# Start-up schedule of the ViT tower kernel: the order of weight preparation, table building and first-tile work on PE, ACT, Pool and DVE

A Trainium2 kernel in raw Bass, reviewed for correctness before it was run.

## The reference

~~~python
import numpy as np
import jax
import jax.numpy as jnp
def _softmax(x, axis=-1):
    return jax.nn.softmax(x, axis=axis)
def _gelu(x):
    return jax.nn.gelu(x, approximate=True)
def _silu(x):
    return jax.nn.silu(x)
def _sigmoid(x):
    return jax.nn.sigmoid(x)
def _layernorm(x, axis=-1, eps=1e-05):
    m = jnp.mean(x, axis=axis, keepdims=True)
    v = jnp.var(x, axis=axis, keepdims=True)
    return (x - m) / jnp.sqrt(v + eps)
def _scatter_add(tgt, idx, src, axis=0):
    return tgt.at[idx].add(src)
def _segment_sum(src, seg, n):
    return jax.ops.segment_sum(src, seg, n)
kernel_name = 'mk_vit_tower_d1_tok_img4096_r4_1325e6'
def setup_inputs(seed: int=0):
    np.random.seed(seed)
    _w = jnp.asarray
    def _rec_inputs():
        import jax
        import jax.numpy as jnp
        _rk = jax.random.key(seed)
        x = -0.0064186 + 0.999588 * jax.random.normal(jax.random.fold_in(_rk, 1), (16, 128, 64, 2), jnp.float32)
        return x
    x = _rec_inputs()
    def _L0_tok_setup():
        import jax, jax.numpy as jnp
        import numpy as np
        import math
        H, N, C, L_VAL = (128, 64, 1, 1024)
        EPS = 1e-07
        def _reciprocal(x, epsilon):
            xc = jnp.conj(x)
            return xc / (x * xc + epsilon)
        key = jax.random.key(seed)
        k1, k2, k3 = jax.random.split(key, 3)
        log_dt = math.log(0.001) + jax.random.uniform(k1, (H,), dtype=jnp.float32) * (math.log(0.1) - math.log(0.001))
        log_dt = jnp.tile(log_dt[:, None], (1, 2))
        lam_im = jax.random.normal(k2, (N,), dtype=jnp.float32)
        Lambda = jnp.stack([-0.5 * jnp.ones((N,), jnp.float32), lam_im], axis=-1)
        W = jax.random.normal(k3, (C, H, N, 2), dtype=jnp.float32)
        return {'log_dt': log_dt, 'Lambda': Lambda, 'W': W, 'L': L_VAL}
    _L0_tok_all = _L0_tok_setup()
    _L0_tok_in = {k: v for k, v in _L0_tok_all.items() if k in ('log_dt', 'Lambda')}
    del _L0_tok_all
    def _L0_attn_setup():
        import jax, jax.numpy as jnp
        import numpy as np
        BLOCK_H = 32
        BLOCK_W = 32
        N_FEAT = 1024
        K_FEAT = 1024
        key = jax.random.key(seed)
        k1, k2, k3 = jax.random.split(key, 3)
        data = jax.random.normal(k1, (4, 256, K_FEAT), dtype=jnp.float32)
        weight = jax.random.normal(k2, (N_FEAT, K_FEAT), dtype=jnp.float32) * 0.02
        nb, kb = (N_FEAT // BLOCK_H, K_FEAT // BLOCK_W)
        block_pattern = jax.random.randint(k3, (nb, kb), 0, 2, dtype=jnp.int32)
        mask = jnp.repeat(jnp.repeat(block_pattern, BLOCK_H, axis=0), BLOCK_W, axis=1)
        return {'data': data, 'weight': weight, 'mask': mask}
    _L0_attn_all = _L0_attn_setup()
    _L0_attn_in = {k: v for k, v in _L0_attn_all.items() if k in ('weight', 'mask')}
    del _L0_attn_all
    def _L0_ffn_setup():
        import jax, jax.numpy as jnp
        import numpy as np
        def sparsemax(z):
            E = z.shape[-1]
            z_sorted = -jnp.sort(-z, axis=-1)
            z_cum = jnp.cumsum(z_sorted, axis=-1)
            k = jnp.arange(1, E + 1, dtype=z.dtype)
            support = 1.0 + k * z_sorted > z_cum
            k_z = jnp.sum(support, axis=-1, keepdims=True)
            tau_sum = jnp.take_along_axis(z_cum, k_z.astype(jnp.int32) - 1, axis=-1)
            tau = (tau_sum - 1.0) / k_z.astype(z.dtype)
            return jnp.maximum(z - tau, 0.0)
        key = jax.random.key(seed)
        ks = jax.random.split(key, 6)
        B, S, D_IN, D_OUT, E, R = (8, 512, 1024, 1024, 8, 16)
        x = jax.random.normal(ks[0], (B, S, D_IN), dtype=jnp.float32)
        W_base = jax.random.normal(ks[1], (D_OUT, D_IN), dtype=jnp.float32) * D_IN ** (-0.5)
        b_base = jax.random.normal(ks[2], (D_OUT,), dtype=jnp.float32) * 0.01
        W_router = jax.random.normal(ks[3], (E, D_IN), dtype=jnp.float32) * D_IN ** (-0.5)
        b_router = jnp.zeros((E,), dtype=jnp.float32)
        lora_A = jax.random.normal(ks[4], (E, D_IN, R), dtype=jnp.float32) * D_IN ** (-0.5)
        lora_B = jnp.zeros((E, R, D_OUT), dtype=jnp.float32)
        return {'x': x, 'W_base': W_base, 'b_base': b_base, 'W_router': W_router, 'b_router': b_router, 'lora_A': lora_A, 'lora_B': lora_B}
    _L0_ffn_all = _L0_ffn_setup()
    _L0_ffn_in = {k: v for k, v in _L0_ffn_all.items() if k in ('W_base', 'b_base', 'W_router', 'b_router', 'lora_A', 'lora_B')}
    del _L0_ffn_all
    return {'x': x, 'L0_tok_log_dt': _L0_tok_in['log_dt'], 'L0_tok_Lambda': _L0_tok_in['Lambda'], 'L0_attn_weight': _L0_attn_in['weight'], 'L0_attn_mask': _L0_attn_in['mask'], 'L0_ffn_W_base': _L0_ffn_in['W_base'], 'L0_ffn_b_base': _L0_ffn_in['b_base'], 'L0_ffn_W_router': _L0_ffn_in['W_router'], 'L0_ffn_b_router': _L0_ffn_in['b_router'], 'L0_ffn_lora_A': _L0_ffn_in['lora_A'], 'L0_ffn_lora_B': _L0_ffn_in['lora_B']}
def reference(x, L0_tok_log_dt, L0_tok_Lambda, L0_attn_weight, L0_attn_mask, L0_ffn_W_base, L0_ffn_b_base, L0_ffn_W_router, L0_ffn_b_router, L0_ffn_lora_A, L0_ffn_lora_B):
    import jax
    import jax.numpy as jnp
    def _L0_tok_ref(log_dt, Lambda, W, L):
        import jax, jax.numpy as jnp
        import numpy as np
        import math
        H, N, C, L_VAL = (128, 64, 1, 1024)
        EPS = 1e-07
        def _reciprocal(x, epsilon):
            xc = jnp.conj(x)
            return xc / (x * xc + epsilon)
        Lam = Lambda[:, 0] + 1j * Lambda[:, 1]
        Wc = W[..., 0] + 1j * W[..., 1]
        dt = jnp.exp(log_dt)
        dt_Lambda = dt[:, None, 0] * Lambda[None, :, 0] + 1j * (dt[:, None, 1] * Lambda[None, :, 1])
        pos = jnp.arange(L, dtype=jnp.float32)
        gt0 = (Lam.real > 0).astype(dt_Lambda.real.dtype)
        P_max = jax.lax.stop_gradient(dt_Lambda * (gt0 * (L - 1)))
        dt_Lambda_neg = dt_Lambda * (1 - 2 * gt0)
        num = jnp.exp(dt_Lambda_neg) - 1
        den = jnp.exp(dt_Lambda_neg * L) - 1
        Wc = Wc * num * _reciprocal(den * Lam, EPS)
        P = dt_Lambda[..., None] * pos - P_max[..., None]
        K = jnp.einsum('chn,hnl->chl', Wc, jnp.exp(P))
        return K.real.astype(jnp.float32)
    def _L0_attn_ref(data, weight, mask):
        import jax, jax.numpy as jnp
        import numpy as np
        BLOCK_H = 32
        BLOCK_W = 32
        N_FEAT = 1024
        K_FEAT = 1024
        N, K = weight.shape
        nb, kb = (N // BLOCK_H, K // BLOCK_W)
        block_mask = mask.reshape(nb, BLOCK_H, kb, BLOCK_W).astype(jnp.float32).sum(axis=(1, 3)) > 0
        elem_mask = jnp.repeat(jnp.repeat(block_mask, BLOCK_H, axis=0), BLOCK_W, axis=1)
        w_masked = weight * elem_mask.astype(weight.dtype)
        out = jnp.einsum('bsk,nk->bsn', data, w_masked)
        return out
    def _L0_ffn_ref(x, W_base, b_base, W_router, b_router, lora_A, lora_B):
        import jax, jax.numpy as jnp
        import numpy as np
        def sparsemax(z):
            E = z.shape[-1]
            z_sorted = -jnp.sort(-z, axis=-1)
            z_cum = jnp.cumsum(z_sorted, axis=-1)
            k = jnp.arange(1, E + 1, dtype=z.dtype)
            support = 1.0 + k * z_sorted > z_cum
            k_z = jnp.sum(support, axis=-1, keepdims=True)
            tau_sum = jnp.take_along_axis(z_cum, k_z.astype(jnp.int32) - 1, axis=-1)
            tau = (tau_sum - 1.0) / k_z.astype(z.dtype)
            return jnp.maximum(z - tau, 0.0)
        base_out = jnp.einsum('bsd,od->bso', x, W_base) + b_base
        logits = jnp.einsum('bsd,ed->bse', x, W_router) + b_router
        weights = sparsemax(logits)
        h = jnp.einsum('bsd,edr->bser', x, lora_A)
        expert_out = jnp.einsum('bser,bse,ero->bso', h, weights, lora_B)
        return base_out + expert_out
    h = _L0_tok_ref(L0_tok_log_dt, L0_tok_Lambda, x, 1024)
    h = h + _L0_attn_ref(_layernorm(h, axis=-1), L0_attn_weight, L0_attn_mask)
    h = h + _L0_ffn_ref(_layernorm(h, axis=-1), L0_ffn_W_base, L0_ffn_b_base, L0_ffn_W_router, L0_ffn_b_router, L0_ffn_lora_A, L0_ffn_lora_B)
    return h
_drawn_inputs = setup_inputs
def setup_inputs(seed=0):
    import zlib
    import numpy as np
    out = dict(_drawn_inputs(seed))
    spreads = {'L0_ffn_b_router': (0.0, 0.344), 'L0_ffn_lora_B': (0.0, 0.1)}
    factors = {'L0_ffn_b_base': 6.447}
    for name, (base, spread) in spreads.items():
        noise = np.random.default_rng([zlib.crc32(name.encode()), seed]).standard_normal(out[name].shape)
        drawn = base * np.exp(spread * noise) if base else spread * noise
        out[name] = jnp.asarray(drawn.astype(out[name].dtype))
    for name, factor in factors.items():
        out[name] = (out[name] * factor).astype(out[name].dtype)
    return out
~~~

## The kernel before

This version passed the check below.

Parts that the change does not touch are left out, as marked.

~~~python
import concourse.bass as bass
from concourse import mybir
from contextlib import ExitStack
C, H, N, L = 16, 128, 64, 1024
E, R = 8, 16
P = 128
HT = P // C
TILES = H // HT
KC = L // P
HALF = 512
NA, NB1, NB0 = 8, 8, 16
NM = NA + NB0 + NB1
SA, SB0, SB1 = slice(0, NA), slice(NA, NA + NB0), slice(NA + NB0, NM)
CAT = E * R + E
NWT = L // P
LN_EPS, REC_EPS = 1e-5, 1e-7
K_ID, K_BLK, K_MUL, K_OFF, K_COL = 0, P, 2 * P, 2 * P + NM, 2 * P + 2 * NM
COL_G, COL_H, COL_S, COL_NS, COL_BX, COL_BY, COL_HALF, COL_BQ, COL_EPS = range(9)
K_ALL = K_COL + 9
ROUND = 12582912.0
TWO_PI = 6.28318500518798828125
INV_TWO_PI = 0.15915494309189535
LOG2E, LN2_HI, LN2_LO = 1.4426950408889634, 0.693359375, -2.12194440054690583e-4
DT_STEPS = 14
ROUNDS = (slice(0, 2 * HT), slice(2 * HT, H))
ARG_STEPS, Q_NORM, Q_STEPS = 2, 10, 12
# ... lines 27 to 43 left out
def build_vit_tower(nc, x, log_dt, lam, w_attn, mask, w_base, b_base, w_router, b_router, lora_a, lora_b,
                    consts, out):
    F, FR, I32, BF = mybir.dt.float32, mybir.dt.float32r, mybir.dt.int32, mybir.dt.bfloat16
    ALU, ACT, AX = mybir.AluOpType, mybir.ActivationFunctionType, mybir.AxisListType
    with ExitStack() as ctx:
        def sb(name, shape, dt=F):
            return ctx.enter_context(nc.sbuf_tensor(name, shape, dt))
        def sb_twice(raw_name, raw_shape, raw_dt, name, shape):
            with nc.sbuf_tensor(raw_name, raw_shape, raw_dt) as raw:
                pass
            return raw, sb(name, shape, FR)
        def ps(name, shape):
            return ctx.enter_context(nc.psum_tensor(name, shape, F))
        def sem(name):
            return ctx.enter_context(nc.semaphore(name))
# ... lines 59 to 98 left out
        gs, tau = sb("gs", [P, 6, E]), sb("tau", [P, 1])
        cat = sb("cat", [P, CAT])
        wa_sum, wa_neg = sb("wa_sum", [P, NWT]), sb("wa_neg", [P, NWT])
        mask_sum = sb("mask_sum", [P, NWT, L // 32])
        acc_a = ps("acc_a", [P, L])
        acc_b = ps("acc_b", [P, L])
        turnp = ps("turnp", [P, L])
        small = ps("small", [P, HALF])
        xps = ps("xps", [P, HALF])
        consts_in, ldt_in, lam_in, bias_in, biasr_in, lora_in, lorb_in, rt_in, x_in = (sem(n) for n in (
            "consts_in", "ldt_in", "lam_in", "bias_in", "biasr_in", "lora_in", "lorb_in", "rt_in", "x_in"))
        wa_in = [sem(f"wa_in{j}") for j in range(NWT)]
        wb_in = [sem(f"wb_in{j}") for j in range(NWT)]
        mask_in = [sem(f"mask_in{j}") for j in range(NWT)]
        out_stored = [sem("out_stored0"), sem("out_stored1")]
        dt_step, dt_t, turn_step, arg_step, arg_a, arg_f = (sem(n) for n in (
# ... lines 115 to 122 left out
        wb_t, wb_high, wb_low = (sem(n) for n in ("wb_t", "wb_high", "wb_low"))
        rt_t, rt_copied, cat_hi, cat_lo = (sem(n) for n in ("rt_t", "rt_copied", "cat_hi", "cat_lo"))
        lorb_hi, lorb_lo = sem("lorb_hi"), sem("lorb_lo")
        x_twice, w_ready, tab_chain, tab_exponent, tab_phase, tab_exp, tab_sin = (sem(n) for n in (
            "x_twice", "w_ready", "tab_chain", "tab_exponent", "tab_phase", "tab_exp", "tab_sin"))
        v_chain, b_chain, v_ready, b_ready = sem("v_chain"), sem("b_chain"), sem("v_ready"), sem("b_ready")
        k_out = sem("k_out")
        rows_out = nc.dram_tensor("rows_out", (4, 32, L), F, kind="Internal").ap()
# ... lines 131 to 134 left out
        h2t_ready, h2t_hi, h2t_lo, cat_ready, gate_chain, hw_ready = (sem(n) for n in (
            "h2t_ready", "h2t_hi", "h2t_lo", "cat_ready", "gate_chain", "hw_ready"))
        hwt_ready, hwt_hi, hwt_lo, ffn_ready, bias_added, out_ready = (sem(n) for n in (
            "hwt_ready", "hwt_hi", "hwt_lo", "ffn_ready", "bias_added", "out_ready"))
        mean_added = sem("mean_added")
        ident = kst[:, K_ID:K_ID + P]
        def col(i):
            return kst[:, K_COL + i:K_COL + i + 1]
        flat = lambda b: b[:, :, :, :].rearrange("p x y z -> p (x y z)")
        wa_rows = [wa_raw[:, j, :] for j in range(NWT)]
        wb_rows = [wb_raw[:, j, :] for j in range(NWT)]
        mask_rows = [mask_raw[:, j, :] for j in range(NWT)]
        rt_rows = E * KC
        rt_stage = hw_sb[0:rt_rows, :, :].rearrange("p e r -> p (e r)")
        cat_raw = wr_raw[:, :, 1, :]
        slot = [b[:, 2 * H * i:2 * H * (i + 1)].rearrange("p (s h) -> p s h", s=2)
                for b in (lb_raw, bias) for i in range(4)]
        def block_bank(j):
            bank = acc_a[:, HALF:L] if j % 2 else acc_a[:, 0:HALF] if j < NWT // 2 else small
            return bank[:, 0:L // 32]
        BY_POOL = (1, 3, 5)
        CENTRE_LAST = 4
        HK = KC // 2
        def raw_half(i):
            return wa_raw[:, i // 2, (i % 2) * HALF:(i % 2 + 1) * HALF]
        def half_bank(i):
            return acc_b[:, (i % 2) * HALF:(i % 2 + 1) * HALF]
        def raws(n):
            return sum(2 for j in BY_POOL if j < n // 2) + (n % 2 if n // 2 in BY_POOL else 0)
        def half_of(w, i):
            return w[:, i // 2, (i % 2) * HK:(i % 2 + 1) * HK, :].rearrange("p k n -> p (k n)")
        G, Q, HG = 4, 4, HT // 4
        kt_pairs = turnp[:, :].rearrange("p (g a x) -> p g a x", g=G, a=NA)
        v_second = turnp[:, :].rearrange("p (h a c) -> p h a c", h=HT, a=NA)
        def by_pair(v):
            return v[:, :, :].rearrange("p a (g x) -> p g a x", g=G)
        def turned_of(t):
            return tmp[:, :] if not later(t, 2) else flat(b_sb)
        h_n = lambda v, n: v.rearrange("p (h n) -> p h n", n=n)
        two_h_n = lambda v, n: v.rearrange("p (i h n) -> p i h n", i=2, n=n)
        spare, spare_lo = h2[0], x1_raw
        u_1, er_1 = h_n(spare[:, 0:HT * NM], NM), h_n(spare[:, HT * NM:2 * HT * NM], NM)
        xy_1, pp_1, qq_1 = (two_h_n(spare[:, a:b], n) for a, b, n in (
            (HALF, HALF + 2 * HT * NA, NA), (HALF + 2 * HT * NA, HALF + 4 * HT * NA, NB1),
            (HALF + 4 * HT * NA, HALF + 4 * HT * NA + 2 * HT * NB0, NB0)))
        g_1, h_1 = (h_n(spare_lo[:, i * HT * (NA + NB0):(i + 1) * HT * (NA + NB0)], NA + NB0) for i in range(2))
        k_1 = h_n(spare_lo[:, 0:HT * NM], NM)
        a_1 = h_n(spare_lo[:, HALF:HALF + HT * NB1], NB1)
        x_v = x.rearrange("c (t h) n r -> t h c (n r)", h=HT)
        out_v = out.rearrange("c (t h) l -> t h c l", h=HT)
        lora_v = lora_a.rearrange("e (k p) r -> k p e r", p=P)
        LOOP = range(2, TILES - 4)
# ... lines 187 to 218 left out
        def _(sp):
# ... lines 220 to 240 left out
            for k in range(KC):
                sp.dma_start(cat_raw[:, k, 0:E * R].rearrange("p (e r) -> p e r", e=E), lora_v[k]).then_inc(lora_in, 16)
            load_x(2)
            sp.dma_start(bias_r[:, :], b_router.partition_broadcast(P)).then_inc(biasr_in, 16)
# ... lines 245 to 270 left out
        def _(pe):
            def block_sums(j):
                pe.wait_ge(mask_summed, j + 1)
                if j >= 2:
# ... lines 275 to 277 left out
            def dt_transposes():
# ... lines 279 to 282 left out
                mm.then_inc(dt_t, 1)
            def wa_transposes(j):
                if j < CENTRE_LAST:
                    pe.wait_ge(wa_centred, j + 1)
                else:
                    pe.wait_ge(wa_centred_last, j + 1 - CENTRE_LAST)
                for i in (2 * j, 2 * j + 1):
                    if i >= 2:
# ... lines 291 to 298 left out
                    mm.then_inc(wa_t, 1)
            def wa_rows_ready(n):
                pe.wait_ge(wa_high, 2 * n)
                pe.wait_ge(wa_low, raws(2 * n) // 2)
                pe.wait_ge(wa_low_direct, 2 * n - raws(2 * n))
            def wb_half(i):
                j = i // 2
                if i >= 2:
                    pe.wait_ge(wb_high, i - 1)
                    pe.wait_ge(wb_low, i - 1)
                else:
                    pe.wait_ge(wa_high, 2 * NWT)
                    pe.wait_ge(wa_copied, raws(2 * NWT))
                    pe.wait_ge(wa_low_direct, 2 * NWT - raws(2 * NWT))
                pe.wait_ge(wb_in[j], 16)
                for k in range(HK):
                    c = (i % 2 * HK + k) * P
                    mm = pe.transpose(half_bank(i)[:, k * P:(k + 1) * P], wb_rows[j][:, c:c + P], ident)
                mm.then_inc(wb_t, 1)
            def x_transposes(t):
                pe.wait_ge(x_twice, t + 1)
                if later(t, 1):
# ... lines 321 to 324 left out
            def k_transposed(t):
                pe.wait_ge(v_ready, t + 1)
                pe.wait_ge(b_ready, t + 1)
                if later(t, 1):
                    pe.wait_ge(kt_turned, t)
# ... lines 330 to 339 left out
            def product_part(acc, n, a, w, k, first, last):
                cols = acc[:, n * HALF:(n + 1) * HALF].rearrange("p (j n) -> p j n", n=P)
                rows = w[:, n * HK:(n + 1) * HK, k, :] if k is not None else \
                    w[:, n * HALF:(n + 1) * HALF].rearrange("p (j n) -> p j n", n=P)
                return pe.matmul(cols, a, rows, start=first, stop=last)
            def product(acc, hi, lo, w_hi, w_lo, k, first, last, halves=(0, 1)):
# ... lines 346 to 348 left out
                return mm
            def first_attention(n, chunks, beside=None):
                for k in chunks:
                    mm = product(acc_a, x2_hi[:, k, :], x2_lo[:, k, :], wa_hi, wa_lo, k, k == 0, k == KC - 1, (n,))
                    if n == 1 and k == KC - 1:
                        mm.then_inc(attn_ready, 1)
                    if beside is not None and k in beside:
                        wb_half(beside[k])
            def lora_router(t):
                x_hi, x_lo = x2_of(t)
                for k in range(KC):
                    pe.matmul(small[:, 0:2 * CAT], x_hi[:, k, :], wr[:, k, :, :].rearrange("p s n -> p (s n)"),
                              start=k == 0, stop=False)
                    mm = pe.matmul(small[:, 0:CAT], x_lo[:, k, :], wr[:, k, 0, :], start=False, stop=k == KC - 1)
                mm.then_inc(cat_ready, 1)
            def gated_transpose(t):
                pe.wait_ge(hw_ready, t + 1)
                pe.transpose(small[:, 0:P], hw_sb[:, :, :].rearrange("p e r -> p (e r)"), ident).then_inc(hwt_ready, 1)
            def base(t, k, halves=(0, 1)):
                x_hi, x_lo = x2_of(t)
# ... lines 369 to 375 left out
            def step(t, par):
                pe.wait_ge(kt_turned, t + 1)
                h2_transposes(t - 1, 1 - par)
                pe.wait_ge(kt_lo, t + 1)
                for k in range(KC):
                    attention(t, k)
                pe.wait_ge(h2t_lo, t)
                if real(t + 1):
                    k_transposed(t + 1)
                pe.wait_ge(hwt_lo, t - 1)
                lora_router(t - 1)
                pe.wait_ge(out_ready, t - 1)
                for k in range(KC):
                    if k == 2 and real(t + 2):
                        x_transposes(t + 2)
                    if k == KC // 2 and at(t, TILES - 1):
                        h2_transposes(t, par)
                    if k == KC - 3:
                        gated_transpose(t - 1)
                    base(t - 1, k)
                pe.wait_ge(hwt_lo, t)
                experts()
            dt_transposes()
            block_sums(0)
            block_sums(1)
            wa_transposes(0)
            x_transposes(0)
            block_sums(2)
            wa_transposes(1)
            block_sums(3)
            wa_transposes(2)
            block_sums(4)
            k_transposed(0)
            wa_transposes(3)
            block_sums(5)
            block_sums(6)
            block_sums(7)
            wa_transposes(4)
            x_transposes(1)
            wa_transposes(5)
            pe.wait_ge(kt_lo, 1)
            wa_rows_ready(NWT // 2)
            first_attention(0, range(0, 2))
            wa_transposes(6)
            first_attention(0, range(2, 4))
            wa_transposes(7)
            first_attention(0, range(4, 6))
            pe.wait_ge(rt_in, 16)
            pe.transpose(small[:, HALF - rt_rows:HALF], rt_stage, ident[0:rt_rows, 0:rt_rows]).then_inc(rt_t, 1)
            x_transposes(2)
            wb_half(0)
            wb_half(1)
            first_attention(0, range(6, KC))
            k_transposed(1)
            wa_rows_ready(NWT)
            first_attention(1, range(KC), {0: 2, 2: 3, 3: 4, 4: 5, 6: 6, 7: 7})
            wb_half(8)
            pe.wait_ge(h2_ready, 1)
            pe.wait_ge(kt_lo, 2)
            half = {1: 9, 2: 10, 3: 11, 4: 12, 5: 13, 6: 14}
            for k in range(KC):
                attention(1, k)
                if k == KC // 2 - 1:
                    pe.wait_ge(kt_turned, 2)
                    h2_transposes(0, 0)
                if k in half:
                    wb_half(half[k])
            wb_half(15)
            pe.wait_ge(h2t_lo, 1)
            pe.wait_ge(cat_lo, 1)
            lora_router(0)
            pe.wait_ge(wb_high, 2 * NWT)
            pe.wait_ge(wb_low, 2 * NWT)
            for k in range(KC):
                if k == KC // 2:
                    k_transposed(2)
                if k == KC - 3:
                    x_transposes(3)
                if k == KC - 2:
                    gated_transpose(0)
                base(0, k)
            pe.wait_ge(lorb_lo, 1)
            pe.wait_ge(hwt_lo, 1)
            experts()
            steps(pe, step)
            pe.wait_ge(h2t_lo, TILES)
            pe.wait_ge(hwt_lo, TILES - 1)
            lora_router(TILES - 1)
            pe.wait_ge(out_ready, TILES - 1)
# ... lines 465 to 475 left out
        def _(act):
# ... lines 477 to 480 left out
            def q_sines(r):
# ... lines 482 to 484 left out
                act.activation(slot[7][:, :, hs], slot[2][:, :, hs], ACT.Sin, scale=TWO_PI / 2).then_inc(half_sines, 1)
            def wa_centre(j):
                act.wait_ge(wa_masked, j + 1)
                act.activation(wa_neg[:, j:j + 1], wa_sum[:, j:j + 1], ACT.Copy, scale=-1.0 / L).then_inc(wa_mean, 1)
                act.wait_ge(wa_mean, j + 1)
                act.activation(wa_rows[j], wa_rows[j], ACT.Identity, bias=wa_neg[:, j:j + 1]).then_inc(wa_centred, 1)
            def wa_copies(j):
                for i in (2 * j, 2 * j + 1):
                    act.wait_ge(wa_t, i + 1)
                    act.activation(half_of(wa_hi, i), half_bank(i), ACT.Copy).then_inc(wa_high, 1)
                if j in BY_POOL:
                    for i in (2 * j, 2 * j + 1):
                        act.activation(raw_half(i), half_bank(i), ACT.Copy).then_inc(wa_copied, 1)
            def wb_highs(i):
                act.wait_ge(wb_t, i + 1)
                if i == 0:
                    act.wait_ge(mask_summed, NWT)
                act.activation(half_of(wb_hi, i), half_bank(i), ACT.Copy).then_inc(wb_high, 1)
            def x_rows_twice(t):
                act.wait_ge(x_in, t * 16 + 16)
                if later(t, 1):
# ... lines 506 to 512 left out
            def sines(t):
                act.wait_ge(tab_phase, t + 1)
                if later(t, 2):
                    act.wait_ge(b_ready, 1 if at(t, 2) else t)
                u, _, g, h, a = phases_of(t)
                xy_, p_, q_ = sines_of(t)
# ... lines 519 to 525 left out
            def exp_and_sin(t):
                exponentials(t)
                sines(t)
            def k_high(t):
                act.wait_ge(kt_ready, t + 1)
                if later(t, 2):
                    act.wait_ge(attn_ready, t)
                act.activation(by_pair(x1_of(t)[0]), kt_pairs, ACT.Copy).then_inc(kt_hi, 1)
            def h2_centre(t, par):
                s = st2[:, par, :]
                act.wait_ge(h2_ready, t + 1)
                act.activation(s[:, 1:2], s[:, 0:1], ACT.Copy, scale=-1.0 / L).then_inc(h2_mean, 1)
                act.wait_ge(h2_mean, t + 1)
                act.activation(h2[par][:, :], h2[par][:, :], ACT.Identity, bias=s[:, 1:2]).then_inc(h2_centred, 1)
            def h2_deviation(t, par):
                s = st2[:, par, :]
                act.wait_ge(h2_centred, t + 1)
                act.activation(junk[:, :], h2[par][:, :], ACT.Square, accum_out=s[:, 2:3]).then_inc(h2_square, 1)
                act.wait_ge(h2_square, t + 1)
                act.activation(s[:, 3:4], s[:, 2:3], ACT.Sqrt, scale=1.0 / L, bias=col(COL_EPS)).then_inc(h2_dev, 1)
            def k_sum(t):
                act.wait_ge(h1_in, (t + 1) * 16)
                if later(t, 1):
                    act.wait_ge(rs1_chain, t * 4)
                act.activation(junk[:, :], h1[:, :], ACT.Copy, accum_out=st1[:, 0:1]).then_inc(h1_summed, 1)
            def k_deviation(t):
                act.wait_ge(h1_summed, t + 1)
                act.activation(st1[:, 1:2], st1[:, 0:1], ACT.Copy, scale=-1.0 / L).then_inc(h1_stat, 1)
# ... lines 554 to 556 left out
                act.activation(st1[:, 3:4], st1[:, 2:3], ACT.Sqrt, scale=1.0 / L, bias=col(COL_EPS)).then_inc(h1_dev, 1)
            def h2_high(t):
                act.wait_ge(h2t_ready, t + 1)
                act.activation(x2_of(t)[0][:, :, :].rearrange("p k n -> p (k n)"), turnp[:, :], ACT.Copy)\
                    .then_inc(h2t_hi, 1)
            def gated_high(t):
                act.wait_ge(hwt_ready, t + 1)
                act.activation(hw_hi[:, :], small[:, 0:P], ACT.Copy).then_inc(hwt_hi, 1)
            def step(t, par):
                act.wait_ge(ffn_ready, t - 1)
                h2_high(t - 1)
                k_sum(t)
                k_deviation(t)
                if real(t + 2):
                    x_rows_twice(t + 2)
                    exp_and_sin(t + 2)
                if real(t + 1):
                    k_high(t + 1)
                h2_centre(t, par)
                h2_deviation(t, par)
                gated_high(t - 1)
            act.dma_start(lam_sb[0:N, :], lam).then_inc(lam_in, 16)
            act.dma_start(lam_sb[N:P, :], lam).then_inc(lam_in, 16)
            act.dma_start(xn[:, :, :].rearrange("p n r -> p (n r)"), x_v[0]).then_inc(x_in, 16)
            act.dma_start(rt_stage, w_router.rearrange("e (k p) -> (e k) p", p=P)).then_inc(rt_in, 16)
            act.wait_ge(ldt_in, 16)
            act.activation(junk[:, 0:1], ldt[:, 0:1], ACT.Exp)
            act.wait_ge(consts_in, 16)
            wa_centre(0)
            x_rows_twice(0)
            q_tanh(0)
            exponentials(0)
            q_sines(0)
            sines(0)
            wa_copies(0)
            sines(1)
            q_sines(1)
            wa_centre(1)
            wa_copies(1)
            wa_centre(2)
            wa_copies(2)
            wa_centre(3)
            x_rows_twice(1)
            q_tanh(1)
            exponentials(1)
            k_high(0)
            wa_copies(3)
            wa_copies(4)
            wa_copies(5)
            wa_copies(6)
            x_rows_twice(2)
            wa_copies(7)
            wb_highs(0)
            wb_highs(1)
            k_high(1)
            for i in range(2, 6):
                wb_highs(i)
            k_sum(0)
            k_deviation(0)
            wb_highs(6)
            wb_highs(7)
            act.wait_ge(lora_in, 16 * KC)
            act.wait_ge(rt_copied, 1)
            act.activation(wr[:, :, 0, :], cat_raw, ACT.Copy).then_inc(cat_hi, 1)
            wb_highs(8)
            exponentials(2)
            h2_centre(0, 0)
            wb_highs(9)
            wb_highs(10)
            sines(2)
            wb_highs(11)
            wb_highs(12)
            h2_high(0)
            for i in range(13, 2 * NWT):
                wb_highs(i)
            k_sum(1)
            k_deviation(1)
            h2_deviation(0, 0)
            act.wait_ge(lorb_in, 16)
            act.activation(lb_hi[:, :], lb_raw[:, :], ACT.Copy).then_inc(lorb_hi, 1)
            x_rows_twice(3)
            exp_and_sin(3)
            k_high(2)
            gated_high(0)
            h2_centre(1, 1)
            h2_deviation(1, 1)
            steps(act, step)
            act.wait_ge(attn_ready, TILES)
            h2_high(TILES - 1)
            gated_high(TILES - 1)
        @block.gpsimd
        def _(pool):
            def parameters(r):
                n = r * Q_STEPS
                def link(op):
                    nonlocal n
                    op.then_inc(qstep, 1)
                    n += 1
                    pool.wait_ge(qstep, n)
# ... lines 656 to 696 left out
            def table_b(t):
                pool.wait_ge(b_chain, t * 3 + 1)
                if t > 0:
                    pool.wait_ge(kt_ready, t)
                pool.wait_ge(v_chain, t * 4 + 3)
                pool.tensor_tensor(whole(b_sb), *b_factors(t, 0), ALU.mult).then_inc(b_chain, 1)
                pool.tensor_tensor(b_terms(h2[1]), *b_factors(t, 1), ALU.mult).then_inc(b_chain, 1)
                pool.wait_ge(b_chain, t * 3 + 3)
                pool.tensor_tensor(whole(b_sb), whole(b_sb), b_terms(h2[1]), ALU.add).then_inc(b_ready, 1)
            def wa_centre(j):
                pool.wait_ge(wa_masked, j + 1)
                pool.tensor_scalar(wa_neg[:, j:j + 1], wa_sum[:, j:j + 1], -1.0 / L, 0.0, ALU.mult, ALU.add)\
                    .then_inc(wa_mean_last, 1)
                pool.wait_ge(wa_mean_last, j + 1 - CENTRE_LAST)
                pool.tensor_scalar(wa_rows[j], wa_rows[j], 1.0, wa_neg[:, j:j + 1], ALU.mult, ALU.add)\
                    .then_inc(wa_centred_last, 1)
            def wa_lows(j):
                pool.wait_ge(wa_copied, raws(2 * j + 2))
                pool.tensor_tensor(wa_lo[:, j], wa_rows[j].rearrange("p (k n) -> p k n", n=P), wa_hi[:, j].bitcast(F),
                                   ALU.subtract).then_inc(wa_low, 1)
            parameters(0)
            table_b(0)
            wa_lows(1)
            wa_centre(4)
            wa_centre(5)
            wa_lows(3)
            wa_centre(6)
            wa_centre(7)
            table_b(1)
            wa_lows(5)
            parameters(1)
            pool.wait_ge(cat_hi, 1)
            pool.tensor_tensor(wr[:, :, 1, :], cat_raw, wr[:, :, 0, :].bitcast(F), ALU.subtract).then_inc(cat_lo, 1)
            pool.wait_ge(tab_phase, 4)
            table_b(2)
            pool.wait_ge(lorb_hi, 1)
            pool.tensor_tensor(lb_lo[:, :], lb_raw[:, :], lb_hi[:, :].bitcast(F), ALU.subtract).then_inc(lorb_lo, 1)
            def add_bias(t, par):
                pool.wait_ge(h2t_ready, t + 1)
                pool.wait_ge(h2_dev, t + 1)
                pool.tensor_tensor(h2[par][:, :], h2[par][:, :], st2[:, par, 1:2].to_broadcast([P, L]), ALU.subtract)\
                    .then_inc(mean_added, 1)
                pool.wait_ge(mean_added, t + 1)
                pool.tensor_tensor(h2[par][:, :], h2[par][:, :], bias[:, :], ALU.add).then_inc(bias_added, 1)
            def step(t, par):
                add_bias(t - 1, 1 - par)
            pool.wait_ge(bias_in, 16)
            add_bias(0, 0)
            steps(pool, step)
            add_bias(TILES - 1, 1)
        @block.vector
        def _(dve):
            def chained(s, base):
                n = [base]
                def link(op):
# ... lines 752 to 779 left out
            def dec_and_turn():
                dve.wait_ge(dt_t, 1)
                dve.tensor_scalar(dec[:, :], small[:, 0:P], lam_sb[:, 0:1], None, ALU.mult)
                dve.tensor_scalar(turn[:, :], small[:, P:2 * P], lam_sb[:, 1:2], None, ALU.mult).then_inc(turn_step, 1)
                dve.wait_ge(turn_step, 3)
                dve.tensor_scalar(turn[:, :], turn[:, :], INV_TWO_PI, None, ALU.mult).then_inc(turn_step, 1)
                dve.wait_ge(turn_step, 4)
            def q_arguments(r):
                link = chained(arg_step, r * ARG_STEPS)
                hs = ROUNDS[r]
# ... lines 790 to 803 left out
            def reciprocal_of_norm(r):
                dve.wait_ge(qstep, r * Q_STEPS + Q_NORM)
                dve.reciprocal(slot[1][:, 1, ROUNDS[r]], slot[1][:, 0, ROUNDS[r]]).then_inc(norm_reciprocal, 1)
            def mask_sums(j):
                dve.wait_ge(mask_in[j], 16)
                dve.tensor_reduce(mask_sum[:, j, :], mask_rows[j].rearrange("p (k b) -> p k b", b=32), AX.X, ALU.add)\
                    .then_inc(mask_summed, 1)
            def wa_mask(j):
                dve.wait_ge(blk_ready, j + 1)
                dve.wait_ge(wa_in[j], 16)
                blocks = block_bank(j).unsqueeze(2).to_broadcast([P, L // 32, 32])
                rows = wa_rows[j].rearrange("p (k b) -> p k b", b=32)
                dve.scalar_tensor_tensor(rows, blocks, 0.0, rows, ALU.is_gt, ALU.mult, accum_out=wa_sum[:, j:j + 1])\
                    .then_inc(wa_masked, 1)
            def wa_lows(j):
                dve.wait_ge(wa_t, 2 * j + 2)
                for i in (2 * j, 2 * j + 1):
                    dve.wait_ge(wa_high, i + 1)
                    dve.tensor_tensor(half_of(wa_lo, i), half_bank(i), half_of(wa_hi, i).bitcast(F), ALU.subtract)\
                        .then_inc(wa_low_direct, 1)
            def wb_lows(i):
                dve.wait_ge(wb_high, i + 1)
                dve.wait_ge(wb_t, i + 1)
# ... lines 827 to 830 left out
            def decay(t, s, n):
                return er_of(t)[:, :, s].unsqueeze(1).to_broadcast([P, 2, HT, n])
            def phases(t):
                link = chained(tab_chain, t * 3)
                heads = bass.ds(t * HT, HT)
# ... lines 836 to 843 left out
                dve.scalar_tensor_tensor(h, ab, col(COL_H), ab, ALU.mult, ALU.max)
                dve.scalar_tensor_tensor(a, u[:, :, SB1], -1.0, u[:, :, SB1], ALU.mult, ALU.max).then_inc(tab_phase, 1)
            def v_factors(t):
                heads = bass.ds(t * HT, HT)
# ... lines 848 to 861 left out
            def table_v(t):
# ... lines 863 to 869 left out
                if later(t, 1):
                    dve.wait_ge(kt_ready, t)
                    dve.wait_ge(b_ready, t)
                if at(t, 1):
                    dve.wait_ge(kt_turned, t)
# ... lines 875 to 887 left out
            def table_b(t):
# ... lines 889 to 894 left out
                dve.wait_ge(b_chain, t * 3 + 3)
                dve.tensor_tensor(whole(b_sb), whole(b_sb), b_terms(tmp), ALU.add).then_inc(b_ready, 1)
            def k_low(t):
                dve.wait_ge(kt_hi, t + 1)
                hi, lo = x1_of(t)
                if at(t, 2):
                    dve.wait_ge(attn_ready, t)
                dve.tensor_tensor(by_pair(lo), kt_pairs, by_pair(hi).bitcast(F), ALU.subtract).then_inc(kt_lo, 1)
            def k_turn(t):
                if at(t, 1):
                    dve.wait_ge(h1_in, t * 16)
                dve.transpose(turned_of(t).rearrange("p (g x a) -> p g a x", g=G, a=NA), kt_pairs).then_inc(kt_turned, 1)
            def reciprocal_deviation(s, dev, s_chain, t):
# ... lines 908 to 915 left out
                dve.tensor_tensor(s[:, 4:5], s[:, 5:6], s[:, 7:8], ALU.mult).then_inc(s_chain, 1)
            def attention_residual(t, par):
                dve.wait_ge(attn_ready, t + 1)
                dve.wait_ge(rs1_chain, t * 4 + 4)
                dve.scalar_tensor_tensor(h2[par][:, :], acc_a[:, :], st1[:, 4:5], h1[:, :], ALU.mult, ALU.add,
                                         accum_out=st2[:, par, 0:1]).then_inc(h2_ready, 1)
            def gates(t, par):
# ... lines 923 to 927 left out
                dve.wait_ge(rs2_chain, t * 4 + 4)
                link(dve.tensor_copy(cat[:, :], small[:, CAT:2 * CAT]))
                link(dve.tensor_tensor(cat[:, :], small[:, 0:CAT], cat[:, :], ALU.add))
                link(dve.scalar_tensor_tensor(z, cat[:, E * R:CAT], st2[:, par, 4:5], bias_r[:, :], ALU.mult, ALU.add))
                link(dve.tensor_tensor(gate[:, 0], z_j, z_i, ALU.is_ge))
                dve.tensor_reduce(cnt, gate[:, 0], AX.X, ALU.add)
# ... lines 934 to 939 left out
                dve.tensor_tensor(hw_sb[:, :, :], cat[:, 0:E * R].rearrange("p (e r) -> p e r", e=E),
                                  w.unsqueeze(2).to_broadcast([P, E, R]), ALU.mult).then_inc(hw_ready, 1)
            def h2_low(t):
                dve.wait_ge(h2t_hi, t + 1)
                hi, lo = x2_of(t)
# ... lines 945 to 947 left out
            def gated_low(t):
                dve.wait_ge(hwt_hi, t + 1)
                dve.tensor_tensor(hw_lo[:, :], small[:, 0:P], hw_hi[:, :].bitcast(F), ALU.subtract).then_inc(hwt_lo, 1)
            def result(t, par, cols=slice(0, L)):
                dve.wait_ge(bias_added, t + 1)
                h = h2[par][:, cols]
                dve.scalar_tensor_tensor(h, acc_b[:, cols], st2[:, par, 4:5], h, ALU.mult, ALU.add).then_inc(out_ready, 1)
            def h1_reciprocal(t):
                reciprocal_deviation(st1, h1_dev, rs1_chain, t)
            def h2_reciprocal(t, par):
                reciprocal_deviation(st2[:, par, :], h2_dev, rs2_chain, t)
            def step(t, par):
                h2_low(t - 1)
                h2_reciprocal(t - 1, 1 - par)
                if real(t + 1):
                    table_b(t + 1)
                h1_reciprocal(t)
                if real(t + 2):
                    phases(t + 2)
                dve.wait_ge(out_stored[par], t * 8 - 8 * par)
                attention_residual(t, par)
                if real(t + 1):
                    k_low(t + 1)
                gates(t - 1, 1 - par)
                if real(t + 1):
                    k_turn(t + 1)
                if real(t + 2):
                    v_factors(t + 2)
                gated_low(t - 1)
                if real(t + 2):
                    table_v(t + 2)
                if at(t, TILES - 1):
                    h2_low(t)
                dve.wait_ge(ffn_ready, t)
                result(t - 1, 1 - par)
            dt_exponential()
            mask_sums(0)
            signs()
            dec_and_turn()
            wa_mask(0)
            mask_sums(1)
            q_arguments(0)
            phases(0)
            reciprocal_of_tanh(0)
            q_arguments(1)
            phases(1)
            wa_mask(1)
            mask_sums(2)
            mask_sums(3)
            wa_lows(0)
            wa_mask(2)
            reciprocal_of_norm(0)
            decay_b(0)
            mask_sums(4)
            v_factors(0)
            wa_mask(3)
            table_v(0)
            wa_lows(2)
            mask_sums(5)
            wa_mask(4)
            mask_sums(6)
            wa_mask(5)
            mask_sums(7)
            wa_mask(6)
            k_low(0)
            k_turn(0)
            wa_mask(7)
            wa_lows(4)
            decay_b(1)
            v_factors(1)
            table_v(1)
            wa_lows(6)
            wa_lows(7)
            reciprocal_of_tanh(1)
            dve.wait_ge(rt_t, 1)
            dve.tensor_copy(cat_raw[:, :, E * R:CAT],
                            small[:, HALF - rt_rows:HALF].rearrange("p (e k) -> p k e", e=E)).then_inc(rt_copied, 1)
            wb_lows(0)
            wb_lows(1)
            phases(2)
            for i in range(2, 5):
                wb_lows(i)
            k_low(1)
            k_turn(1)
            wb_lows(5)
            h1_reciprocal(0)
            wb_lows(6)
            dve.wait_ge(b_ready, 2)
            attention_residual(0, 0)
            wb_lows(7)
            wb_lows(8)
            reciprocal_of_norm(1)
            wb_lows(9)
            wb_lows(10)
            decay_b(2)
            v_factors(2)
            wb_lows(11)
            phases(3)
            wb_lows(12)
            h2_low(0)
            wb_lows(13)
            wb_lows(14)
            wb_lows(15)
            table_v(2)
            h2_reciprocal(0, 0)
            h1_reciprocal(1)
            dve.wait_ge(biasr_in, 16)
            gates(0, 0)
            dve.wait_ge(b_ready, 3)
            attention_residual(1, 1)
            gated_low(0)
            k_low(2)
            k_turn(2)
            v_factors(3)
            table_v(3)
            dve.wait_ge(ffn_ready, 1)
            result(0, 0)
            steps(dve, step)
            h2_reciprocal(TILES - 1, 1)
            gates(TILES - 1, 1)
            gated_low(TILES - 1)
            for n in range(2):
                dve.wait_ge(ffn_ready, TILES + n)
                result(TILES - 1, 1, slice(n * HALF, (n + 1) * HALF))
_INS = ['x', 'L0_tok_log_dt', 'L0_tok_Lambda', 'L0_attn_weight', 'L0_attn_mask', 'L0_ffn_W_base', 'L0_ffn_b_base',
        'L0_ffn_W_router', 'L0_ffn_b_router', 'L0_ffn_lora_A', 'L0_ffn_lora_B']
def kernel(**inputs):
    import numpy as _np
    import concourse.bacc as _bacc
    from concourse import mybir as _mybir
    from concourse.bass_utils import run_bass_kernel_spmd as _run
# ... lines 1079 to 1083 left out
    for name, a in arrays.items():
        args.append(nc.dram_tensor(name, a.shape, _mybir.dt.from_np(a.dtype), kind="ExternalInput").ap())
    out = nc.dram_tensor("out", (C, H, L), _mybir.dt.float32, kind="ExternalOutput").ap()
# ... lines 1087 to 1089 left out
~~~

## The change

The change re-interleaves the prologue, so that transposing and splitting the attention weights, building the first tables and starting the first attention product overlap more closely. ACT now centres six of the eight attention weight row blocks (`CENTRE_LAST = 6`) and Pool only the last two. The router transpose and `router_columns` move forward, so `cat_hi` and `cat_lo` are ready well before `lora_router(0)`. Round 1 of the parameter work, `phases(3)` and `table_v(2)` move later, which lets `attention_residual(1, 1)` and the tile 0 statistics start sooner.

~~~diff
--- before.py
+++ after.py
@@ -152,9 +152,9 @@
         def block_bank(j):
             bank = acc_a[:, HALF:L] if j % 2 else acc_a[:, 0:HALF] if j < NWT // 2 else small
             return bank[:, 0:L // 32]
         BY_POOL = (1, 3, 5)
-        CENTRE_LAST = 4
+        CENTRE_LAST = 6
         HK = KC // 2
         def raw_half(i):
             return wa_raw[:, i // 2, (i % 2) * HALF:(i % 2 + 1) * HALF]
         def half_bank(i):
@@ -396,52 +396,50 @@
                 pe.wait_ge(hwt_lo, t)
                 experts()
             dt_transposes()
             block_sums(0)
+            wa_transposes(0)
             block_sums(1)
-            wa_transposes(0)
             x_transposes(0)
             block_sums(2)
             wa_transposes(1)
             block_sums(3)
             wa_transposes(2)
+            pe.wait_ge(rt_in, 16)
+            pe.transpose(small[:, HALF - rt_rows:HALF], rt_stage, ident[0:rt_rows, 0:rt_rows]).then_inc(rt_t, 1)
+            wa_transposes(3)
             block_sums(4)
             k_transposed(0)
-            wa_transposes(3)
             block_sums(5)
             block_sums(6)
-            block_sums(7)
             wa_transposes(4)
             x_transposes(1)
-            wa_transposes(5)
             pe.wait_ge(kt_lo, 1)
             wa_rows_ready(NWT // 2)
             first_attention(0, range(0, 2))
+            block_sums(7)
+            first_attention(0, range(2, 3))
+            wa_transposes(5)
+            first_attention(0, range(3, 5))
             wa_transposes(6)
-            first_attention(0, range(2, 4))
+            first_attention(0, range(5, KC))
             wa_transposes(7)
-            first_attention(0, range(4, 6))
-            pe.wait_ge(rt_in, 16)
-            pe.transpose(small[:, HALF - rt_rows:HALF], rt_stage, ident[0:rt_rows, 0:rt_rows]).then_inc(rt_t, 1)
-            x_transposes(2)
             wb_half(0)
             wb_half(1)
-            first_attention(0, range(6, KC))
+            wa_rows_ready(NWT)
+            first_attention(1, range(0, 4), {1: 2, 3: 3})
+            x_transposes(2)
             k_transposed(1)
-            wa_rows_ready(NWT)
-            first_attention(1, range(KC), {0: 2, 2: 3, 3: 4, 4: 5, 6: 6, 7: 7})
-            wb_half(8)
+            first_attention(1, range(4, KC), {4: 4, 5: 5, 6: 6, 7: 7})
+            half = {0: 8, 1: 9, 2: 10, 3: 11, 4: 12, 5: 13, 6: 14, 7: 15}
             pe.wait_ge(h2_ready, 1)
             pe.wait_ge(kt_lo, 2)
-            half = {1: 9, 2: 10, 3: 11, 4: 12, 5: 13, 6: 14}
             for k in range(KC):
                 attention(1, k)
                 if k == KC // 2 - 1:
                     pe.wait_ge(kt_turned, 2)
                     h2_transposes(0, 0)
-                if k in half:
-                    wb_half(half[k])
-            wb_half(15)
+                wb_half(half[k])
             pe.wait_ge(h2t_lo, 1)
             pe.wait_ge(cat_lo, 1)
             lora_router(0)
             pe.wait_ge(wb_high, 2 * NWT)
@@ -588,51 +586,54 @@
             exponentials(0)
             q_sines(0)
             sines(0)
             wa_copies(0)
+            wa_centre(1)
+            wa_centre(2)
+            wa_copies(1)
+            wa_centre(3)
+            wa_copies(2)
             sines(1)
+            wa_copies(3)
+            x_rows_twice(1)
+            wa_centre(4)
             q_sines(1)
-            wa_centre(1)
-            wa_copies(1)
-            wa_centre(2)
-            wa_copies(2)
-            wa_centre(3)
-            x_rows_twice(1)
+            k_high(0)
+            wa_centre(5)
+            wa_copies(4)
             q_tanh(1)
             exponentials(1)
-            k_high(0)
-            wa_copies(3)
-            wa_copies(4)
             wa_copies(5)
-            wa_copies(6)
-            x_rows_twice(2)
-            wa_copies(7)
-            wb_highs(0)
-            wb_highs(1)
-            k_high(1)
-            for i in range(2, 6):
-                wb_highs(i)
-            k_sum(0)
-            k_deviation(0)
-            wb_highs(6)
-            wb_highs(7)
             act.wait_ge(lora_in, 16 * KC)
             act.wait_ge(rt_copied, 1)
             act.activation(wr[:, :, 0, :], cat_raw, ACT.Copy).then_inc(cat_hi, 1)
+            wa_copies(6)
+            wa_copies(7)
+            x_rows_twice(2)
+            wb_highs(0)
+            wb_highs(1)
+            k_sum(0)
+            k_deviation(0)
+            wb_highs(2)
+            wb_highs(3)
+            k_high(1)
+            for i in range(4, 8):
+                wb_highs(i)
+            h2_centre(0, 0)
             wb_highs(8)
+            wb_highs(9)
+            h2_deviation(0, 0)
+            wb_highs(10)
+            wb_highs(11)
             exponentials(2)
-            h2_centre(0, 0)
-            wb_highs(9)
-            wb_highs(10)
+            h2_high(0)
+            wb_highs(12)
+            wb_highs(13)
             sines(2)
-            wb_highs(11)
-            wb_highs(12)
-            h2_high(0)
-            for i in range(13, 2 * NWT):
-                wb_highs(i)
+            wb_highs(14)
+            wb_highs(15)
             k_sum(1)
             k_deviation(1)
-            h2_deviation(0, 0)
             act.wait_ge(lorb_in, 16)
             act.activation(lb_hi[:, :], lb_raw[:, :], ACT.Copy).then_inc(lorb_hi, 1)
             x_rows_twice(3)
             exp_and_sin(3)
@@ -716,19 +717,16 @@
                                    ALU.subtract).then_inc(wa_low, 1)
             parameters(0)
             table_b(0)
             wa_lows(1)
-            wa_centre(4)
-            wa_centre(5)
             wa_lows(3)
             wa_centre(6)
             wa_centre(7)
+            wa_lows(5)
             table_b(1)
-            wa_lows(5)
-            parameters(1)
             pool.wait_ge(cat_hi, 1)
             pool.tensor_tensor(wr[:, :, 1, :], cat_raw, wr[:, :, 0, :].bitcast(F), ALU.subtract).then_inc(cat_lo, 1)
-            pool.wait_ge(tab_phase, 4)
+            parameters(1)
             table_b(2)
             pool.wait_ge(lorb_hi, 1)
             pool.tensor_tensor(lb_lo[:, :], lb_raw[:, :], lb_hi[:, :].bitcast(F), ALU.subtract).then_inc(lorb_lo, 1)
             def add_bias(t, par):
@@ -979,8 +977,12 @@
                 if at(t, TILES - 1):
                     h2_low(t)
                 dve.wait_ge(ffn_ready, t)
                 result(t - 1, 1 - par)
+            def router_columns():
+                dve.wait_ge(rt_t, 1)
+                dve.tensor_copy(cat_raw[:, :, E * R:CAT],
+                                small[:, HALF - rt_rows:HALF].rearrange("p (e k) -> p k e", e=E)).then_inc(rt_copied, 1)
             dt_exponential()
             mask_sums(0)
             signs()
             dec_and_turn()
@@ -988,74 +990,70 @@
             mask_sums(1)
             q_arguments(0)
             phases(0)
             reciprocal_of_tanh(0)
-            q_arguments(1)
-            phases(1)
             wa_mask(1)
             mask_sums(2)
-            mask_sums(3)
             wa_lows(0)
             wa_mask(2)
+            mask_sums(3)
+            wa_mask(3)
             reciprocal_of_norm(0)
             decay_b(0)
-            mask_sums(4)
             v_factors(0)
-            wa_mask(3)
             table_v(0)
             wa_lows(2)
+            mask_sums(4)
+            phases(1)
+            wa_mask(4)
             mask_sums(5)
-            wa_mask(4)
+            k_low(0)
+            q_arguments(1)
+            wa_mask(5)
             mask_sums(6)
-            wa_mask(5)
+            wa_lows(4)
+            wa_mask(6)
             mask_sums(7)
-            wa_mask(6)
-            k_low(0)
             k_turn(0)
             wa_mask(7)
-            wa_lows(4)
+            router_columns()
+            wa_lows(6)
             decay_b(1)
             v_factors(1)
+            wa_lows(7)
             table_v(1)
-            wa_lows(6)
-            wa_lows(7)
             reciprocal_of_tanh(1)
-            dve.wait_ge(rt_t, 1)
-            dve.tensor_copy(cat_raw[:, :, E * R:CAT],
-                            small[:, HALF - rt_rows:HALF].rearrange("p (e k) -> p k e", e=E)).then_inc(rt_copied, 1)
-            wb_lows(0)
-            wb_lows(1)
+            for i in range(0, 3):
+                wb_lows(i)
+            h1_reciprocal(0)
+            wb_lows(3)
             phases(2)
-            for i in range(2, 5):
+            k_low(1)
+            for i in range(4, 7):
                 wb_lows(i)
-            k_low(1)
-            k_turn(1)
-            wb_lows(5)
-            h1_reciprocal(0)
-            wb_lows(6)
             dve.wait_ge(b_ready, 2)
             attention_residual(0, 0)
-            wb_lows(7)
-            wb_lows(8)
+            k_turn(1)
+            for i in range(7, 10):
+                wb_lows(i)
             reciprocal_of_norm(1)
-            wb_lows(9)
             wb_lows(10)
+            wb_lows(11)
+            h2_reciprocal(0, 0)
+            h2_low(0)
+            wb_lows(12)
+            wb_lows(13)
             decay_b(2)
             v_factors(2)
-            wb_lows(11)
-            phases(3)
-            wb_lows(12)
-            h2_low(0)
-            wb_lows(13)
             wb_lows(14)
             wb_lows(15)
+            h1_reciprocal(1)
+            dve.wait_ge(b_ready, 3)
+            attention_residual(1, 1)
             table_v(2)
-            h2_reciprocal(0, 0)
-            h1_reciprocal(1)
             dve.wait_ge(biasr_in, 16)
             gates(0, 0)
-            dve.wait_ge(b_ready, 3)
-            attention_residual(1, 1)
+            phases(3)
             gated_low(0)
             k_low(2)
             k_turn(2)
             v_factors(3)
~~~

## The check

The check is the build for the chip, then a run in the instruction-level simulator with its race detector on. The run must end, and the outputs must be finite and agree with the reference within bounds. The ways it can end:

A. it passes
B. a data race: two accesses to the same memory (SBUF, PSUM or DRAM) that nothing orders, a PSUM bank conflict among them
C. a semaphore race: a wait that different increments can meet, or an increment or clear that is not ordered with a wait and can change what the wait sees
D. deadlock or hang: instructions wait on each other for ever, whether the build finds the cycle, the simulator stops, or the run times out
E. NaN or inf turns up in an output or on the way
F. wrong values: finite, but they differ from the reference by more than the check allows
G. a read of memory that was never written or still holds another tile's data, or an access out of bounds
H. the build refuses the kernel: no space, an operand or instruction that the hardware rules do not allow, or a check of the builder such as low-precision accumulation
I. the chip stops the program with an error

## The review, before the run

Every engine runs its list in order with hand-placed semaphores. A reordering is therefore safe only if the waits form no cycle across the four lists and no buffer lost an ordering it had through program order.

**Engine lists, walked against each other.**
- Through `table_v(0)` everything resolves. `wa_transposes(0..2)` need `wa_centred` 1 to 3 and the bank readers `wa_copies(0)`, `wa_lows(0)` and `wa_copies(1)`, all of which come earlier on their engines.
- `wa_lows(2)` needs `wa_t` 6 and `wa_high` 6. ACT runs `wa_copies(2)` before `sines(1)`, so this is met.
- `phases(1)` then raises `tab_phase` to 2, which releases `sines(1)`. `wa_copies(3)` gets `wa_t` 8, and `wa_centre(4)` gets `wa_masked` 5 from `wa_mask(4)`.

After that point the two lists read:
- ACT: `wa_centre(4)`, `q_sines(1)`, `k_high(0)`.
- DVE: `wa_mask(4)`, `mask_sums(5)`, `k_low(0)`, `q_arguments(1)`.

`k_low(0)` begins with `dve.wait_ge(kt_hi, t + 1)`, so it needs `kt_hi` 1. Only `k_high(0)` supplies that, and on ACT it stands behind `q_sines(1)`.

`q_sines(1)` takes the sine of `slot[2][:, :, hs]` for the round 1 heads (16 to 127). That range-reduced argument should come from `q_arguments(1)`, presumably signalled by `arg_f`. The wait is in hidden lines. It must exist, because `q_sines(0)` runs before `sines(0)` and nothing else shown would order it.

`q_arguments(1)` is behind `k_low(0)` on DVE. So DVE waits for ACT and ACT waits for DVE.

The old order had no such cycle: `q_arguments(1)` came directly after `reciprocal_of_tanh(0)`, far ahead of `k_low(0)`.

The other engines cannot break the cycle:
- PE passes `block_sums(5)` and stops in `block_sums(6)` on `mask_summed` 7, which follows `q_arguments(1)` on DVE.
- Pool stops in `wa_centre(6)` on `wa_masked` 7, with the count at 5.

If `q_sines` had no such wait, the same place would be an unordered or never-written read of `slot[2]`.

**Other doubtful places.**
- `dve.wait_ge(b_ready, 3)` now precedes `table_v(2)`, while Pool's `table_b(2)` needs `v_chain` 11. This is safe if `v_factors(2)` supplies three of the four links. The old `pool.wait_ge(tab_phase, 4)` suggests so, since it would have been pointless if `table_v(2)` supplied the third.
- Dropping that wait is necessary, because `phases(3)` now follows the `b_ready` 3 wait. No shared buffer between `phases(3)` and `table_b(2)` is visible.
- Bank `small`: the router transpose writes columns 448 to 511, and `block_sums(4)` and `block_sums(6)` write columns 0 to 31. A start flag clears written-bits and leaves the data, as the Trainium skill's PSUM page states. `router_columns` follows `wa_mask(7)`, hence `blk_ready` 8, so PE has finished those writes.
- Earlier reads of `small` by `dec_and_turn` precede `mask_sums(1)`, on which PE waits.
- `block_sums(7)` writes the upper half of `acc_a` while `first_attention(0, ...)` fills the lower half. These are different banks.
- `first_attention(1, ...)` follows `wa_rows_ready(NWT)`, which implies `wa_mask(7)` has read its bank.

**Checked and found safe.**
- `CENTRE_LAST = 6`: ACT increments `wa_centred` six times and Pool increments `wa_centred_last` twice. The visible waits use `j + 1 - CENTRE_LAST`.
- `wa_rows_ready(4)` asks for `wa_high` 8, `wa_low` 2 and `wa_low_direct` 4, all reachable.
- `wb_half` 0 to 15 are each issued once, and `wb_highs` and `wb_lows` each cover 0 to 15 in order.
- `attention_residual(0, 0)` still waits for `b_ready` 2 before overwriting the spare tables in `h2[0]`.
- Shapes, dtypes and arithmetic are unchanged.

Least trusted: `k_low(0)` ahead of `q_arguments(1)` on DVE, against `q_sines(1)` ahead of `k_high(0)` on ACT.

Chances: A 9%, B 5%, C 1%, D 82%, E 0.5%, F 1%, G 1%, H 0.4%, I 0.1%.

Forecast: D.

## The result

The version deadlocked.

~~~text
DeadlockException: Deadlock detected!
simulate(): machine quiescent with 29 timeline(s) still parked — deadlock:
  core 0 I-1775: parked on SemWait { wait: SyncWait { sync_type: semaphore, id: 140, ant_name: Some("arg_f"), wait_mode: sem_ge_imm, wait_value: Some(2), wait_reg: None }, receive_overhead_ns: 8 }
  core 0 I-1776: parked on DeviceAcquire { device: Engine { engine: Activation, component: WAIT_STAGE }, role: OTHER, parts: DeviceParts { mask: 65535, mode: 0 } }
  core 0 I-1778: parked on DeviceAcquire { device: Engine { engine: Activation, component: WAIT_STAGE }, role: OTHER, parts: DeviceParts { mask: 65535, mode: 0 } }
  core 0 I-1780: parked on DeviceAcquire { device: Engine { engine: Activation, component: WAIT_STAGE }, role: OTHER, parts: DeviceParts { mask: 65535, mode: 0 } }
  core 0 I-1782: parked on DeviceAcquire { device: Engine { engine: Activation, component: WAIT_STAGE }, role: OTHER, parts: DeviceParts { mask: 65535, mode: 0 } }
  core 0 I-1784: parked on DeviceAcquire { device: Engine { engine: Activation, component: WAIT_STAGE }, role: OTHER, parts: DeviceParts { mask: 65535, mode: 0 } }
  core 0 I-1786: parked on DeviceAcquire { device: Engine { engine: Activation, component: WAIT_STAGE }, role: OTHER, parts: DeviceParts { mask: 65535, mode: 0 } }
  core 0 I-1788: parked on DeviceAcquire { device: Engine { engine: Activation, component: WAIT_STAGE }, role: OTHER, parts: DeviceParts { mask: 65535, mode: 0 } }
  core 0 I-1790: parked on DeviceAcquire { device: Engine { engine: Activation, component: WAIT_STAGE }, role: OTHER, parts: DeviceParts { mask: 65535, mode: 0 } }
  core 0 I-1795: parked on DeviceAcquire { device: Engine { engine: Activation, component: ISSUE_QUEUE }, role: OTHER, parts: DeviceParts { mask: 65535, mode: 0 } }
  core 0 I-2222: parked on SemWait { wait: SyncWait { sync_type: semaphore, id: 150, ant_name: Some("wa_masked"), wait_mode: sem_ge_imm, wait_value: Some(7), wait_reg: None }, receive_overhead_ns: 35 }
  core 0 I-2224: parked on DeviceAcquire { device: Engine { engine: Pool, component: WAIT_STAGE }, role: OTHER, parts: DeviceParts { mask: 65535, mode: 0 } }
  core 0 I-2226: parked on DeviceAcquire { device: Engine { engine: Pool, component: WAIT_STAGE }, role: OTHER, parts: DeviceParts { mask: 65535, mode: 0 } }
  core 0 I-2228: parked on DeviceAcquire { device: Engine { engine: Pool, component: WAIT_STAGE }, role: OTHER, parts: DeviceParts { mask: 65535, mode: 0 } }
[cut]
~~~

## The repair

A later version passed the same check. Against the failing version:

~~~diff
--- before.py
+++ after.py
@@ -590,20 +590,20 @@
             wa_centre(1)
             wa_centre(2)
             wa_copies(1)
             wa_centre(3)
             wa_copies(2)
             sines(1)
             wa_copies(3)
             x_rows_twice(1)
             wa_centre(4)
+            k_high(0)
             q_sines(1)
-            k_high(0)
             wa_centre(5)
             wa_copies(4)
             q_tanh(1)
             exponentials(1)
             wa_copies(5)
             act.wait_ge(lora_in, 16 * KC)
             act.wait_ge(rt_copied, 1)
             act.activation(wr[:, :, 0, :], cat_raw, ACT.Copy).then_inc(cat_hi, 1)
             wa_copies(6)
~~~

## Why

The fault is an order inversion between ACT and DVE in the start-up code, across two handshakes.

**Code order.** On ACT the changed list runs `wa_centre(4)`, then `q_sines(1)`, then `k_high(0)`. On DVE it runs `wa_mask(4)`, `mask_sums(5)`, `k_low(0)`, then `q_arguments(1)`.

`k_low(0)` starts with `dve.wait_ge(kt_hi, t + 1)`, so it needs `kt_hi` at 1. The first increment comes from `k_high(0)`, whose line ends in `.then_inc(kt_hi, 1)`. On ACT, `k_high(0)` stands behind `q_sines(1)`.

The tool shows `arg_f` being waited on with `wait_value: Some(2)`, and the next eight lines are instructions held at Activation's `WAIT_STAGE`. That fits `q_sines(1)`, the second of two rounds. The second `arg_f` increment is then due from `q_arguments(1)`, which stands behind `k_low(0)` on DVE.

So ACT at `q_sines(1)` waits for DVE's `q_arguments(1)`, and DVE at `k_low(0)` waits for ACT's `k_high(0)`. Neither engine can advance.

**The other parked lines.** The Activation lines at `WAIT_STAGE` and `ISSUE_QUEUE` are work queued behind the first wait, not separate causes. I-2222 waits for `wa_masked` at 7. On Pool, `wa_centre` is called only for 6 and 7, so this is `wa_centre(6)` with `j + 1` = 7. DVE has issued `wa_mask(0)` to `wa_mask(4)` before `k_low(0)`, so the count is at most 5. Pool is a victim of the cycle, and the Pool lines behind it are victims too.

**Which edit made it.** Before the change, `q_sines(1)` already stood ahead of `k_high(0)` on ACT. On DVE, `q_arguments(1)` came right after `reciprocal_of_tanh(0)`, long before `k_low(0)`. Both lists met the two handshakes in the same sequence. Moving `q_arguments(1)` after `k_low(0)` inverted DVE's side, while ACT's side kept its order.

**The repair.** It swaps two ACT lines so that `k_high(0)` precedes `q_sines(1)`. `k_high(0)` needs `kt_ready` 1, which depends on `k_transposed(0)`. That in turn needs `v_ready` 1 and `b_ready` 1 from `table_v(0)` and Pool's `table_b(0)`. Before it on PE stands `block_sums(4)`, whose `mask_sums(4)` precedes `k_low(0)` on DVE. None of these depends on `q_arguments(1)`.

`kt_hi` then reaches 1, `k_low(0)` runs, `q_arguments(1)` follows, and `q_sines(1)` is released. `wa_mask(5)`, `mask_sums(6)` and `wa_mask(6)` come after, so Pool gets its `wa_masked` 7. No wait was weakened or removed, so this cures the cycle rather than hiding it.

Restoring `q_arguments(1)` ahead of `k_low(0)` on DVE would remove the same cycle (not run).

The rest of the change stands in the version that passed, so it is not at fault. That covers `CENTRE_LAST = 6`, the earlier router transpose, `router_columns`, the moved `parameters(1)`, the dropped `pool.wait_ge(tab_phase, 4)`, and the moves of `phases(3)` and `table_v(2)`.

**Not settled.** Fourteen of the 29 parked lines are printed, and none of them is shown to be DVE's or PE's. The lines that wait on and raise `arg_f` are left out of the listing. The DVE half of the cycle rests on the code and on the repair working.

## On a chip

The fault would hang a chip as well. The Trainium skill's TensorE page says that ACT and DVE queues are strict FIFO, so neither engine can step past its wait. Its page on debugging hangs lists an unsatisfiable set of semaphore waits as a cause of hangs; no chip run is shown.

## The review in hindsight

The review forecast D and named the exact pair. The deciding step was to set two short lists side by side, "ACT: `wa_centre(4)`, `q_sines(1)`, `k_high(0)`" and "DVE: `wa_mask(4)`, `mask_sums(5)`, `k_low(0)`, `q_arguments(1)`", and see each engine's producer behind its own wait. It also predicted the Pool wait correctly: "Pool stops in `wa_centre(6)` on `wa_masked` 7", which the tool printed.

One inference was right but stronger than its support. "It must exist, because `q_sines(0)` runs before `sines(0)` and nothing else shown would order it" was not forced by the code. In the old order, ACT's `sines(1)` waited for `tab_phase` 2, and DVE raised that in `phases(1)`, after `q_arguments(1)`, which could have covered round 1. Round 0 followed `q_tanh(0)` and `exponentials(0)`, whose waits are not visible.

The review guarded against this by saying that without the wait the same place would be an unordered or never-written read. The tool then printed the guessed semaphore, `arg_f`, at 2.

## What to carry to other kernels

When in-order engine lists are re-interleaved by hand, list for each pair of engines every handshake in both directions and check that both lists meet them in a compatible order. Moving a producer later on one engine is safe only if nothing it now stands behind waits, directly or through others, on work that the other engine has placed after the consumer. In a deadlock report, separate the semaphore waits from the queue-slot waits, then ask which of the waited-for counts was itself held up by another wait.
